# A change to a kernel

A Trainium2 kernel in raw Bass. Each change is traced through the code before it is run; then its result is given, and at the end why.

## The inputs

From the reference program:

~~~python
kernel_name = 'mk_gnn_ffn_d2_gnn_r32_024f51'
~~~

The reference program's inputs, by name, type and shape:

~~~text
x: float32 [3125, 256]
src: int32 [50000]
dst: int32 [50000]
edge_attr_32: float32 [50000, 32]
L0_gnn_We0: float32 [32, 64]
L0_gnn_be0: float32 [64]
L0_gnn_We1: float32 [32, 64]
L0_gnn_be1: float32 [64]
L0_gnn_Wo0: float32 [256]
L0_gnn_bo0: float32 []
L0_gnn_Wo1: float32 [256]
L0_gnn_bo1: float32 []
L0_gnn_Wg0: float32 [256, 256]
L0_gnn_as0: float32 [4, 64]
L0_gnn_ad0: float32 [4, 64]
L0_gnn_Wge0: float32 [64, 256]
L0_gnn_ae0: float32 [4, 64]
L0_gnn_bg0: float32 [256]
L0_gnn_Wg1: float32 [256, 256]
L0_gnn_as1: float32 [1, 256]
L0_gnn_ad1: float32 [1, 256]
L0_gnn_Wge1: float32 [64, 256]
L0_gnn_ae1: float32 [1, 256]
L0_gnn_bg1: float32 [256]
L0_ffn_gate_w: float32 [256, 8]
L0_ffn_gate_b: float32 [8]
L0_ffn_w1: float32 [8, 256, 1024]
L0_ffn_b1: float32 [8, 1024]
L0_ffn_w2: float32 [8, 1024, 256]
L0_ffn_b2: float32 [8, 256]
L1_gnn_lin_w: float32 [1, 256]
L1_gnn_lin_b: float32 [1]
L1_ffn_W_fx: float32 [256, 512]
L1_ffn_b_fx: float32 [512]
L1_ffn_W_x: float32 [256, 512]
L1_ffn_b_x: float32 [512]
L1_ffn_W_slice: float32 [64, 64]
L1_ffn_b_slice: float32 [64]
L1_ffn_W_q: float32 [64, 64]
L1_ffn_W_k: float32 [64, 64]
L1_ffn_W_v: float32 [64, 64]
L1_ffn_W_out: float32 [512, 256]
L1_ffn_b_out: float32 [256]
L1_ffn_temperature: float32 [1, 8, 1, 1]
~~~

## The kernel

This version passes the check below. Parts that the changes do not touch are left out, as marked.

~~~python
from contextlib import ExitStack
import concourse.bass as bass
from concourse import mybir
P = 128
N, E, D = 3125, 50000, 256
NB = -(-N // P)
NP = NB * P
ET = -(-(-(-E // P)) // 14) * 14
RING = 140
PAIRS = ET // 2
QUADS, HELD = ET // 4, RING // 4
FLIGHT = 8
# ... lines 13 to 23 left out
NE, CAP, SLOTS, FF = 8, -(-5 * N // (4 * 8)), 512, 1024
HOPS = 5
SH, SD, SG = 8, 64, 64
# ... lines 27 to 30 left out
def after(count):
    return count + 1
class Linked:
    def __init__(self, eng, sem, base=0):
        self.eng, self.sem, self.base, self.n = eng, sem, base, 0
    def __call__(self, instruction):
        self.n += 1
        instruction.then_inc(self.sem, 1)
        self.eng.wait_ge(self.sem, after(self.base + self.n))
class Space:
# ... lines 41 to 50 left out
        for sem in self.sems:
            self.nc.gpsimd.sem_inc(sem, 1)
    def sb(self, name, shape, dt=F32):
        return self.ctx.enter_context(self.nc.sbuf_tensor(f"{self.tag}_{name}", shape, dt))
    def ps(self, name, shape=(P, 512), dt=F32):
        return self.ctx.enter_context(self.nc.psum_tensor(f"{self.tag}_{name}", list(shape), dt))
    def sem(self, name):
        self.sems.append(self.nc.alloc_semaphore(f"{self.tag}_{name}"))
        return self.sems[-1]
# ... lines 60 to 100 left out
def graph_tables(nc, g, io):
    with ExitStack() as ctx:
# ... lines 103 to 111 left out
        total, upto = s.sb("total", [P, NB]), s.sb("upto", [P, NB])
# ... lines 113 to 116 left out
        counted, summed, table, rooted = s.sem("counted"), s.sem("summed"), s.sem("table"), s.sem("rooted")
# ... lines 118 to 127 left out
        with s.block() as block:
# ... lines 129 to 140 left out
            def _(dve):
# ... lines 142 to 172 left out
                dve.wait_ge(summed, after(1))
# ... lines 174 to 205 left out
                nc.vector.reciprocal(g.dis[:, :], t1[:, :]).then_inc(table, 1)
# ... lines 207 to 211 left out
            def _(pe):
                pe.wait_ge(hot, after(1))
                nc.tensor.matmul(hist[:, 0:NB], zero16[:, :], oh_high[:, 0, :], start=True, stop=False,
                                 skip_group_check=True)
# ... lines 216 to 222 left out
                nc.tensor.matmul(hist[:, 0:NB], zero16[:, :], oh_high[:, 0, :], start=False, stop=True,
                                 skip_group_check=True).then_inc(counted, 1)
# ... lines 225 to 227 left out
                nc.tensor.matmul(prefix[:, 64:64 + NB], g.ones[:, :], g.indeg[:, :], start=True,
                                 stop=True).then_inc(summed, 1)
# ... lines 230 to 236 left out
def load_rows(eng, x, rows, came):
    for c, sem in enumerate(came):
        part = slice(c * ROWS_PART, (c + 1) * ROWS_PART)
        eng.dma_start(x[:, part, :], rows.rearrange("(b p) d -> p b d", p=P)[:, part, :]).then_inc(sem, 16)
def rows_sems(s):
    return [s.sem(f"rows{c}") for c in range(NB // ROWS_PART)]
class Norm:
# ... lines 244 to 248 left out
    def on_vector(self, dve, sem, x, came=()):
        for b in range(NB):
            if came and b % ROWS_PART == 0:
                dve.wait_ge(came[b // ROWS_PART], after(16))
            dve.bn_stats(self.stats[:, b, :], x[:, b, :]).then_inc(sem, 1)
        dve.wait_ge(sem, after(NB))
        link = Linked(dve, sem, NB)
        for b in range(NB):
            last = dve.bn_aggr(self.pair[:, b, :], self.stats[:, b, :])
# ... lines 258 to 265 left out
    def on_scalar(self, act):
        act.wait_ge(self.varied, after(1))
        act.activation(self.root[:, :], self.var[:, :], ACT.Sqrt).then_inc(self.rooted, 1)
def pairs(eng, body):
    with eng.Fori(0, NB // 2) as j:
        body(((2 * j, 0, j), (2 * j + 1, 1, j)))
    if NB % 2:
        body(((NB - 1, 0, NB // 2),))
def lagged(eng, step, ahead=1):
# ... lines 275 to 283 left out
def project_nodes(nc, g, io, layer, x_in, normalise):
# ... lines 285 to 287 left out
    with ExitStack() as ctx:
# ... lines 289 to 305 left out
        fed, t_done, t_copied, m_done, m_read, stored, kept = (
            [s.sem(f"{n}{i}") for i in range(2)]
            for n in ("fed", "t_done", "t_copied", "m_done", "m_read", "stored", "kept"))
        summed, tabled = (s.sem(n) for n in ("summed", "tabled"))
        nm = lambda n: io[f"L0_gnn_{n}{layer}"]
        with s.block() as block:
            @block.sync
            def _(sp):
# ... lines 314 to 319 left out
                def body(blocks):
                    for b, i, j in blocks:
                        sp.wait_ge(m_read[i], after(j + 1))
                        sp.dma_start(g.hx_rows[bass.ds(b * P, P), :], full[i][:, :]).then_inc(stored[i], 16)
                pairs(sp, body)
                sp.wait_ge(tabled, after(1))
                for i, turns in ((0, -(-NB // 2)), (1, NB // 2)):
                    sp.wait_ge(stored[i], after(16 * turns))
                    if normalise:
                        sp.wait_ge(kept[i], after(16 * turns))
            @block.vector
            def _(dve):
# ... lines 332 to 344 left out
                def feed(b, i, j):
                    dve.wait_ge(t_done[i], after(j))
                    if normalise:
                        dve.wait_ge(kept[i], after(16 * j))
# ... lines 349 to 369 left out
                dve.tensor_copy(g.node_d[:, :, 0:H], sums[:, :, H:2 * H]).then_inc(summed, 1)
            @block.scalar
            def _(act):
                if normalise:
                    norm.on_scalar(act)
                def body(blocks):
                    for b, i, j in blocks:
                        act.wait_ge(t_done[i], after(j + 1))
                        act.wait_ge(m_done[i], after(j))
                        act.activation(xt[i][:, :, :].rearrange("p k n -> p (k n)"), turned[i][:, 0:2 * P],
                                       ACT.Copy).then_inc(t_copied[i], 1)
                        if normalise:
                            act.wait_ge(fed[i], after(j + 1))
                            act.dma_start(g.x_norm[bass.ds(b * P, P), :], xs[i][:, :]).then_inc(kept[i], 16)
                pairs(act, body)
                act.wait_ge(summed, after(1))
                act.activation(g.small_sb[:, :, 4], sums[:, :, 2 * H], ACT.Exp, bias=bo[:, 0:1]).then_inc(tabled, 1)
            @block.tensor
            def _(pe):
                pe.wait_ge(wready, after(1))
                def turn(b, i, j):
# ... lines 391 to 406 left out
def edge_terms(s, g, io, banks):
    GROUPS = 4
    LOADS = 7
    WIDE = 448
    PER = EP // GROUPS
    ROUNDS = PER // WIDE
# ... lines 413 to 425 left out
    came = [s.sem(f"e_came{c}") for c in range(LOADS)]
    upped, act_hid, dve_hid, downed, copied = (s.sem(n) for n in ("upped", "act_hid", "dve_hid", "downed", "copied"))
    cols = lambda r: slice(r * WIDE, (r + 1) * WIDE)
    def on_sync(sp):
# ... lines 430 to 437 left out
        for c in range(LOADS):
            sp.dma_start(ea[:, c * PART:(c + 1) * PART], io["edge_attr"][:, c * PART:(c + 1) * PART]).then_inc(came[c], 16)
        sp.wait_ge(copied, after(ROUNDS))
# ... lines 441 to 444 left out
        link = Linked(dve, linked)
# ... lines 446 to 465 left out
    def on_scalar(act):
        for r in range(ROUNDS):
            act.wait_ge(upped, after(r + 1))
            if r >= 2:
                act.wait_ge(downed, after(r - 1))
            act.activation(hid[0][r % 2], up[0][:, 0:WIDE], ACT.Relu, bias=be[:, 0:1]).then_inc(act_hid, 1)
            act.activation(hid[1][r % 2], up[1][:, 0:WIDE], ACT.Relu, bias=be[:, 0:1]).then_inc(act_hid, 1)
    def on_tensor(pe):
        pe.wait_ge(ready, after(1))
        def hidden(r):
            if r % (ROUNDS // LOADS) == 0:
                pe.wait_ge(came[r // (ROUNDS // LOADS)], after(16))
# ... lines 478 to 481 left out
        def outcome(r):
            if r >= 2:
                pe.wait_ge(copied, after(r - 1))
            for k in range(GROUPS):
                mm = pe.matmul(down[r % 2][k * ED:(k + 1) * ED, 0:WIDE], v[:, :], hid[k][r % 2], start=True, stop=True,
                               skip_group_check=True)
# ... lines 488 to 495 left out
        pe.wait_ge(copied, after(ROUNDS))
    def over(eng):
        eng.wait_ge(stored, after(16 * GROUPS))
    return {"sync": on_sync, "vector": on_vector, "scalar": on_scalar, "tensor": on_tensor, "over": over}
class Gather:
    AHEAD = ((60, 70, 70, 70), (34, 42, 46, 58))
    def __init__(self, nc, ctx, g, layer):
        s = Space(nc, ctx, f"gat{layer}")
        self.g, self.sent = g, 0
        self.upto = self.AHEAD[layer]
        self.ring = s.sb("ring", [P, RING, ROW])
        self.came = [s.pool_sem(f"came{k}") for k in range(FLIGHT)]
        self.in_order, self.freed = s.sem("in_order"), s.sem("freed")
        s.arm()
    def on_gpsimd(self, pool, upto):
        for q in range(self.sent, upto):
            if q >= FLIGHT:
                pool.wait_ge(self.came[q % FLIGHT], 32 * (q // FLIGHT))
            if q >= RING // 2:
                pool.wait_ge(self.freed, after(q // 2 - HELD + 1))
            for t in (2 * q, 2 * q + 1):
# ... lines 517 to 519 left out
                ).then_inc(self.came[q % FLIGHT], 16)
        self.sent = upto
    def on_sync(self, sp):
        for q in range(PAIRS):
            sp.wait_ge(self.came[q % FLIGHT], 32 * (q // FLIGHT + 1))
            if q % 2:
                sp.sem_inc(self.in_order, 1)
def lookup(nc, g, layer):
    H = HEADS[layer]
    V = H + 1
    WIDE = V * NB
    GRP = (4, 7)[layer]
    CHUNK = 28
    CHUNKS = ET // CHUNK
    PER = CHUNK // GRP
    BANKS = 6
    assert ET % CHUNK == 0 and CHUNK % GRP == 0 and GRP * WIDE <= 512
    with ExitStack() as ctx:
# ... lines 538 to 549 left out
        value, rest = s.sb("value", [P, V, NB]), s.sb("rest", [P, V, NB])
        bank = [s.ps(f"bank{i}") for i in range(BANKS)]
        numbered, linked, tabled, masked, hotted, looked, multed, picked = (
            s.sem(n) for n in ("numbered", "linked", "tabled", "masked", "hotted", "looked", "multed", "picked"))
        came, high_came = [s.sem(f"came{i}") for i in range(2)], s.sem("high_came")
        flat = lambda t: t[:, :, :].rearrange("p v b -> p (v b)")
        out = g.per_edge[:, :, 0:V] if H == 4 else g.per_edge[:, :, 0:8:4]
        with s.block() as block:
            @block.sync
            def _(sp):
                sp.dma_start(high, g.src_high.rearrange("(p j) -> p j", p=P)).then_inc(high_came, 16)
                for c in range(CHUNKS):
                    if c >= 2:
                        sp.wait_ge(hotted, after(c - 1))
                    sp.dma_start(low[c % 2], across(g.src_low[c * CHUNK * P:(c + 1) * CHUNK * P], CHUNK * P)
                                 ).then_inc(came[c % 2], 16)
# ... lines 566 to 572 left out
            def _(dve):
# ... lines 574 to 579 left out
                dve.tensor_tensor(pieces[:, 2, :], flat(rest), pieces[:, 1, :], ALU.subtract).then_inc(tabled, 1)
                dve.wait_ge(numbered, after(2))
                def spread(c):
                    dve.wait_ge(came[c % 2], after(16 * (c // 2 + 1)))
# ... lines 584 to 617 left out
            def _(pe):
                pe.wait_ge(tabled, after(1))
                for n in range(ET // GRP):
# ... lines 621 to 625 left out
                    for k in range(GRP):
                        j = n * GRP + k - c * CHUNK
                        for piece in range(3):
                            mm = pe.matmul(bank[n % BANKS][:, k * WIDE:(k + 1) * WIDE], hot[c % 2][:, j * P:(j + 1) * P],
                                           pieces[:, piece, :], start=(piece == 0), stop=(piece == 2),
                                           skip_group_check=True)
                    mm.then_inc(looked, 1)
def counts(nc, g, io):
    with ExitStack() as ctx:
        s = Space(nc, ctx, "cnt")
        BANKS = 4
# ... lines 637 to 651 left out
        summed, read, stored = ([s.sem(f"{n}{i}") for i in range(2)] for n in ("summed", "read", "stored"))
# ... lines 653 to 655 left out
        with s.block() as block:
            @block.sync
            def _(sp):
                edges["sync"](sp)
                with sp.Fori(0, NW // 2) as j:
                    for i in range(2):
                        sp.wait_ge(read[i], after(j + 1))
                        sp.dma_start(g.count_rows[bass.ds((2 * j + i) * P, P), :], out[i][:, :]).then_inc(stored[i], 16)
# ... lines 664 to 670 left out
            def _(dve):
# ... lines 672 to 697 left out
                for w in range(NW):
                    last = visit(first, w, lambda: last_pair(dve, w))
# ... lines 700 to 704 left out
            def _(act):
# ... lines 706 to 715 left out
                def evict(w):
                    i, j = w % 2, w // 2
                    act.wait_ge(summed[i], after(j + 1))
                    act.wait_ge(stored[i], after(16 * j))
                    act.activation(out[i][:, :].rearrange("p (n c) -> p n c", n=BANKS), whole[i][:, :, 0:COLS],
                                   ACT.Copy).then_inc(read[i], 1)
                first = 0
                for w in range(NW):
                    act.activation(nodes[:, w % 2, :], minus_half[:, :], ACT.Identity, bias=minus_first[:, w:w + 1]
                                   ).then_inc(numbered_a, 1)
                    last = last_pair(act, w)
# ... lines 727 to 736 left out
            def _(pe):
# ... lines 738 to 742 left out
                for w in range(NW):
                    i, j = w % 2, w // 2
                    pe.wait_ge(read[i], after(j))
                    for n in range(BANKS):
                        pe.matmul(acc[i][n][:, 0:1], zero16[:, 0:P], zero16[:, 0:1], start=True, stop=False,
                                  skip_group_check=True)
                    last = last_pair(pe, w)
# ... lines 750 to 759 left out
                    for n in range(BANKS):
                        mm = pe.matmul(acc[i][n][:, 0:1], zero16[:, 0:P], zero16[:, 0:1], start=False, stop=True,
                                       skip_group_check=True)
                    mm.then_inc(summed[i], 1)
                    first = last
def edge_weights(nc, g, io, layer):
# ... lines 766 to 768 left out
    with ExitStack() as ctx:
# ... lines 770 to 773 left out
        before, here, tail = dsts[:, 0:ET], dsts[:, ET:], dsts[:, :].bitcast(F32)
# ... lines 775 to 794 left out
        with s.block() as block:
            @block.sync
            def _(sp):
                sp.dma_start(before, io["dst_after"][0:EP].rearrange("(p j) -> p j", p=P)).then_inc(loaded, 16)
                sp.dma_start(here, io["dst_after"][1:EP + 1].rearrange("(p j) -> p j", p=P)).then_inc(loaded, 16)
# ... lines 800 to 812 left out
            def _(pool):
# ... lines 814 to 817 left out
                for b in range(NB):
                    pool.indirect_dma_start(
                        out=ends[:, b, :], out_offset=None, in_=g.edge_scan,
                        in_offset=bass.IndirectOffsetOnAxis(ap=g.seg_end[:, b:b + 1], axis=0)).then_inc(gathered, 16)
# ... lines 822 to 931 left out
def aggregate(nc, g, io, layer, out_dram):
    H = HEADS[layer]
    F = D // H
    R = H * (F + 1)
    SLOTS3 = 3
    with ExitStack() as ctx:
# ... lines 938 to 948 left out
        summed, read, finished, consts, linked, zeroed, self_made, turned_up = (
            s.sem(n) for n in ("summed", "read", "finished", "consts", "linked", "zeroed", "self_made", "turned_up"))
# ... lines 951 to 957 left out
        with s.block() as block:
# ... lines 959 to 965 left out
            def _(act):
# ... lines 967 to 972 left out
                def make_self(b):
                    act.wait_ge(loaded[b % SLOTS3], after(16 * n_loads * (b // SLOTS3 + 1)))
                    if b >= 2:
                        act.wait_ge(summed, after(b - 1))
# ... lines 977 to 997 left out
                for i in range(2):
                    act.wait_ge(stored[i], after(16 * TURNS[i]))
            @block.vector
            def _(dve):
# ... lines 1002 to 1039 left out
                def finish(b):
# ... lines 1041 to 1043 left out
                    dve.wait_ge(summed, after(b + 1))
                    dve.wait_ge(stored[i], after(16 * (b // 2)))
                    link(dve.reciprocal(inv[i][:, :], sums[:, :, F]))
                    if layer:
# ... lines 1048 to 1050 left out
                        dve.sem_inc(read, 1)
                    else:
                        link(dve.tensor_tensor(heads(y[i][:, :]), sums[:, :, 0:F],
                                               inv[i][:, :].unsqueeze(2).to_broadcast([P, H, F]), ALU.mult))
                        dve.sem_inc(read, 1)
                        dve.tensor_tensor(y[i][:, :], y[i][:, :], base, ALU.add).then_inc(finished, 1)
                first = 0
                last = visit(first, 0, False, lambda: last_quad(dve, 0))
                for b in range(NB):
# ... lines 1060 to 1065 left out
                    if b + 1 < NB:
                        first, last = last, visit(last, b + 1, False, lambda: last_quad(dve, b + 1))
                finish(NB - 1)
            @block.tensor
            def _(pe):
                pe.wait_ge(zeroed, after(1))
                first = 0
                for b in range(NB):
                    sums = acc[b % 2][:, 0:R]
                    if b >= 2:
                        pe.wait_ge(read, after(b - 1))
                    pe.wait_ge(self_made, after(H * (b + 1)))
                    pe.matmul(sums, g.ident[:, :], looped[b % 2][:, :], start=True, stop=False, skip_group_check=True)
                    last = last_quad(pe, b)
                    with pe.Fori(first, last + 1) as q:
                        rows = at(ring, q % HELD) if layer else at(msg, (q + b) % 2)
                        for k in range(2):
                            pe.wait_ge(ready[k], after(q + b + 1))
                            for n in range(2):
                                t = (2 * k + n) * (ROW if layer else R)
                                mm = pe.matmul(sums, oh[k][:, n, :], rows[:, t:t + R], start=False, stop=False,
                                               skip_group_check=True)
                            mm.then_inc(used[k], 1)
                    pe.matmul(acc[b % 2][:, 0:1], zero[:, :], zero[:, 0:1], start=False, stop=True,
                              skip_group_check=True).then_inc(summed, 1)
                    first = last
LOADS = 5
def load_counts(eng, g):
    part = NB // LOADS
    for c, sem in enumerate(g.counts_came):
# ... lines 1096 to 1098 left out
def count_themselves(dve, g):
    for b in range(NB):
# ... lines 1101 to 1103 left out
        last = dve.tensor_tensor(own, own, g.ident[:, :], ALU.add).then_inc(g.themselves, 1)
    dve.wait_ge(g.themselves, after(NB))
def route(nc, g, io):
    with ExitStack() as ctx:
# ... lines 1108 to 1113 left out
        logits, hot, number, work, before = (cube(n) for n in ("logits", "hot", "number", "work", "before"))
# ... lines 1115 to 1124 left out
        fed, t_done, t_copied, m_done, m_read, kept = ([s.sem(f"{n}{i}") for i in range(2)] for n in (
            "fed", "t_done", "t_copied", "m_done", "m_read", "kept"))
        flat = lambda c: c[:, :, :].rearrange("p b e -> p (b e)")
        with s.block() as block:
# ... lines 1129 to 1144 left out
            def _(dve):
# ... lines 1146 to 1148 left out
                def feed(b, i, j):
                    dve.wait_ge(t_done[i], after(j))
                    dve.wait_ge(kept[i], after(j))
# ... lines 1152 to 1161 left out
                wide = lambda t: t[:, :].unsqueeze(2).to_broadcast([P, NB, NE])
# ... lines 1163 to 1195 left out
                dve.wait_ge(kept[0], after(-(-NB // 2)))
                dve.wait_ge(kept[1], after(NB // 2))
                dve.sem_inc(placed, 1)
            @block.scalar
            def _(act):
                norm.on_scalar(act)
                load_counts(act, g)
                def body(blocks):
                    for b, i, j in blocks:
                        act.wait_ge(t_done[i], after(j + 1))
                        act.wait_ge(m_done[i], after(j))
                        act.activation(xt[i][:, :, :].rearrange("p k n -> p (k n)"), turned[i][:, 0:2 * P],
                                       ACT.Copy).then_inc(t_copied[i], 1)
                    for b, i, j in blocks:
                        act.activation(at(x, b), xs[i][:, :], ACT.Copy).then_inc(kept[i], 1)
# ... lines 1211 to 1214 left out
            def _(pe):
                pe.wait_ge(loaded, after(32))
                def turn(b, i, j):
# ... lines 1218 to 1237 left out
def experts(nc, g, io):
    KF = FF // P
    Q = SLOTS // P
    with ExitStack() as ctx:
# ... lines 1242 to 1250 left out
        turned = [s.ps(f"turned{i}") for i in range(2)]
        down = [s.ps(f"down{q}") for q in range(Q)]
# ... lines 1253 to 1262 left out
        one = lambda ap, e: ap[bass.ds(e, 1)].rearrange("a p k f -> (a p) k f")
        def by_parity(eng, body):
            with eng.Fori(0, NE // 2) as j:
                body(2 * j, 0, j)
                body(2 * j + 1, 1, j)
        with s.block() as block:
            @block.sync
            def _(sp):
                sp.dma_start(b1[:, :, :], io["L0_ffn_b1"].rearrange("e (p c) -> p e c", p=P)).then_inc(b_in, 16)
                sp.wait_ge(b_in, after(16))
                def body(e, i, j):
                    sp.wait_ge(t_done, after(2 * Q * e))
                    sp.dma_start(rows[:, :, :], one(in_d, e)).then_inc(rows_in, 16)
                    sp.wait_ge(u_done, after(KF * e))
                    sp.dma_start(w1[i][:, :, :], one(w1_d, e)).then_inc(w1_in[i], 16)
                    sp.wait_ge(d_chunk, after(KF * e))
                    sp.dma_start(w2[:, :, :], one(w2_d, e)).then_inc(w2_in, 16)
                    sp.wait_ge(d_read, after(Q * e))
                    sp.dma_start(b2[:, :], b2_d[bass.ds(e, 1), :].to_broadcast([P, D])).then_inc(b_in, 16)
                by_parity(sp, body)
            @block.gpsimd
            def _(pool):
                with pool.Fori(0, NE) as e:
# ... lines 1286 to 1290 left out
            def _(dve):
                with dve.Fori(0, NE) as e:
# ... lines 1293 to 1299 left out
            def _(act):
                act.wait_ge(b_in, after(16))
                with act.Fori(0, NE) as e:
# ... lines 1303 to 1306 left out
                    for c in range(KF):
# ... lines 1308 to 1312 left out
                        act.activation(hid[c % 2][:, :], up[c % 2][:, :], ACT.Relu,
                                       bias=b1[:, bass.ds(e, 1), c:c + 1].rearrange("p a f -> p (a f)")).then_inc(act_done, 1)
            @block.tensor
            def _(pe):
                pe.sem_inc(u_done, KF)
                def body(e, i, j):
                    pe.wait_ge(rows_in, after(16 * (e + 1)))
                    pe.wait_ge(t_copied, after(2 * e))
                    for k in range(2):
                        for q in range(Q):
                            pe.transpose(turned[k][:, q * P:(q + 1) * P], rows[:, q, k:D:2], g.ident[:, :]).then_inc(t_done, 1)
                    def first(c):
                        pe.wait_ge(act_done, after(KF * e + c - 1 if c >= 2 else KF * e))
                        for k in range(2):
                            mm = pe.matmul(up[c % 2][:, :], w1[i][:, k, c:FF:KF], xt[:, k, :], start=(k == 0), stop=(k == 1))
                        mm.then_inc(u_done, 1)
                    pe.wait_ge(t_copied, after(2 * (e + 1)))
                    pe.wait_ge(w1_in[i], after(16 * (j + 1)))
                    first(0)
                    for c in range(KF):
                        if c + 1 < KF:
                            first(c + 1)
                        if c == 0:
                            pe.wait_ge(w2_in, after(16 * (e + 1)))
                            pe.wait_ge(d_read, after(Q * e))
                        pe.wait_ge(act_done, after(KF * e + c + 1))
                        for q in range(Q):
                            mm = pe.matmul(down[q][:, 0:D], hid[c % 2][:, q * P:(q + 1) * P], w2[:, c, :],
                                           start=(c == 0), stop=(c == KF - 1), skip_group_check=True)
                        mm.then_inc(d_chunk, 1)
                by_parity(pe, body)
class Gate:
    def __init__(self, s):
        self.w, self.bias, self.junk = s.sb("w", [P, D]), s.sb("bias", [P, 1]), s.sb("junk", [P, D])
        self.h, self.rest = s.sb("h", [P, D]), s.sb("rest", [P, D])
        self.parts = [s.sb(f"parts{i}", [P, 3, D], BF16) for i in range(2)]
        self.dot, self.gate = s.sb("dot", [P, 2]), s.sb("gate", [P, 2])
# ... lines 1350 to 1356 left out
    def on_vector(self, dve, link, i, turn, dis, acc_out, acc_in, came=None):
# ... lines 1358 to 1361 left out
        link(dve.tensor_scalar(hi, self.h[:, :], dis, None, ALU.mult))
        link(dve.scalar_tensor_tensor(self.rest[:, :], self.h[:, :], dis, hi, ALU.mult, ALU.subtract))
        link(dve.tensor_copy(mid, self.rest[:, :]))
        dve.tensor_tensor(low, self.rest[:, :], mid, ALU.subtract).then_inc(self.split[i], 1)
        dve.wait_ge(self.gated[i], after(turn + 1))
        if came:
            dve.wait_ge(*came)
        link(dve.scalar_tensor_tensor(acc_out, self.h[:, :], self.gate[:, i:i + 1], acc_in, ALU.mult, ALU.add))
        dve.sem_inc(self.added[i], 1)
    def on_scalar(self, act, i, turn):
        act.wait_ge(self.dotted[i], after(turn + 1))
        act.activation(self.gate[:, i:i + 1], self.dot[:, i:i + 1], ACT.Sigmoid,
                       bias=self.bias[:, 0:1]).then_inc(self.gated[i], 1)
TURNS = (-(-NB // 2), NB // 2)
def hop_parts(g, parity, b):
    return g.hop_parts[bass.ds(parity * NP + b * P, P), :]
def combine_start(nc, g, io):
# ... lines 1379 to 1381 left out
    WIDE = PART * D // PIECES
    TURN = 3
    MAX32 = 3.4028234663852886e38
    with ExitStack() as ctx:
# ... lines 1386 to 1390 left out
        h, rest, junk = [y[1][:, i, :] for i in range(TURN)], [y[1][:, TURN + i, :] for i in range(2)], y[0][:, 0, :]
        split = [s.sb(f"split{i}", [P, 3, D], BF16) for i in range(TURN)]
        dot, gate, less = s.sb("dot", [P, NB]), s.sb("gate", [P, NB]), s.sb("less", [P, NB])
# ... lines 1394 to 1399 left out
        kept, saved = [s.sem(f"kept{i}") for i in range(TURN)], s.sem("saved")
        came_by = [s.pool_sem(f"came{c}") for c in range(parts)]
        with s.block() as block:
            @block.sync
            def _(sp):
# ... lines 1405 to 1407 left out
                for b in range(NB):
                    sp.wait_ge(parted, after(b + 1))
                    sp.dma_start(hop_parts(g, 0, b), split[b % TURN][:, :, :].rearrange("p n d -> p (n d)")
                                 ).then_inc(kept[b % TURN], 16)
                    if b:
                        sp.wait_ge(added, after(b))
                        sp.dma_start(g.x_gcn[(b - 1) * P:b * P, :], x[:, b - 1, :]).then_inc(saved, 16)
                sp.wait_ge(added, after(NB))
                sp.dma_start(g.x_gcn[(NB - 1) * P:NB * P, :], x[:, NB - 1, :]).then_inc(saved, 16)
                for i in range(TURN):
                    sp.wait_ge(kept[i], after(16 * len(range(i, NB, TURN))))
                sp.wait_ge(saved, after(16 * NB))
            @block.gpsimd
            def _(pool):
                for c in range(parts):
                    if c >= 2:
                        pool.wait_ge(done, after(c - 1))
                    for b in range(PART):
                        col = c * PART + b
                        pool.indirect_dma_start(
                            out=y[c % 2][:, b, :], out_offset=None, in_=g.expert_out,
                            in_offset=bass.IndirectOffsetOnAxis(ap=g.slot_out[:, col:col + 1], axis=0)
                        ).then_inc(came_by[c], 16)
            @block.vector
            def _(dve):
# ... lines 1433 to 1453 left out
                for b in range(NB):
                    last = dve.bn_aggr(norm.pair[:, b, :], norm.stats[:, b, :])
                link(last)
# ... lines 1457 to 1469 left out
                def gated_sum(b):
                    dve.wait_ge(gated, after(b + 1))
                    dve.scalar_tensor_tensor(x[:, b, :], h[b % TURN], gate[:, b:b + 1], x[:, b, :], ALU.mult,
                                             ALU.add).then_inc(added, 1)
                dot_of(0)
                for b in range(NB):
                    high, mid, low = (split[b % TURN][:, n, :] for n in range(3))
                    left = rest[b % 2]
# ... lines 1478 to 1480 left out
                    dve.scalar_tensor_tensor(left, h[b % TURN], g.dis[:, b:b + 1], high, ALU.mult,
# ... lines 1482 to 1489 left out
                    dve.tensor_tensor(low, left, mid, ALU.subtract).then_inc(parted, 1)
                gated_sum(NB - 1)
            @block.scalar
            def _(act):
                for c in range(parts):
                    act.wait_ge(came_by[c], 16 * PART)
                    for b in range(PART):
                        col = c * PART + b
                        act.activation(y[c % 2][:, b, :], y[c % 2][:, b, :], ACT.Copy,
                                       scale=g.share[:, col:col + 1]).then_inc(shared, 1)
                norm.on_scalar(act)
                act.wait_ge(scaled, after(1))
                act.wait_ge(given, after(32))
                def gate_of(b):
                    act.wait_ge(dotted, after(b + 1))
                    act.activation(gate[:, b:b + 1], dot[:, b:b + 1], ACT.Sigmoid, bias=bias[:, 0:1]).then_inc(gated, 1)
                for b in range(NB):
                    if b >= TURN:
                        act.wait_ge(added, after(b - TURN + 1))
                        act.wait_ge(kept[b % TURN], after(16 * (b // TURN)))
                    act.activation(h[b % TURN], x[:, b, :], ACT.Identity, scale=norm.rstd[:, b:b + 1],
                                   bias=less[:, b:b + 1]).then_inc(normed, 1)
                    if b:
                        gate_of(b - 1)
                    act.wait_ge(normed, after(b + 1))
                    act.activation(split[b % TURN][:, 0, :], h[b % TURN], ACT.Copy,
                                   scale=g.dis[:, b:b + 1]).then_inc(top, 1)
# ... lines 1517 to 1533 stand in the diff
                def load(k, c):
                    pool.dma_start(hs[:, c * CHUNK:(c + 1) * CHUNK, :],
                                   g.hop_parts[bass.ds((k % 2) * NP + c * CHUNK * P, CHUNK * P), :].rearrange(
                                       "(b p) d -> p b d", p=P)).then_inc(here[c], 16)
                for c in range(NB // CHUNK):
                    load(0, c)
# ... lines 1540 to 1546 stand in the diff
                            pool.sem_inc(passed, 1)
                        load(k + 1, c)
            @block.sync
            def _(sp):
# ... lines 1551 to 1568 stand in the diff
            @block.vector
            def _(dve):
# ... lines 1571 to 1612 stand in the diff
        s = Space(nc, ctx, "swt")
        wx, wxt = s.sb("wx", [P, 2, HW]), s.sb("wxt", [P, 2, 4, P])
        wsl = s.sb("wsl", [P, SG])
        bx, bxw = s.sb("bx", [SD, SH]), s.sb("bxw", [SD, SH, P])
        bsl, inv_t = s.sb("bsl", [P, SG]), s.sb("inv_t", [P, SH])
        turn = [s.ps(f"turn{k}") for k in range(2)]
        both = [s.ps(f"both{o}") for o in range(2)]
        bias_ps = s.ps("bias_ps")
        loaded, linked, turned, copied, ready, folded = (
            s.sem(n) for n in ("loaded", "linked", "turned", "copied", "ready", "folded"))
        nm = lambda n: io[f"L1_ffn_{n}"]
        with s.block() as block:
            @block.sync
            def _(sp):
                sp.dma_start(a.x[:, :, :], g.x_gcn.rearrange("(b p) d -> p b d", p=P)).then_inc(loaded, 16)
                sp.dma_start(wx[:, :, :], nm("W_x").rearrange("(p k) n -> p k n", p=P)).then_inc(loaded, 16)
                for o in range(2):
                    sp.dma_start(wsl[o * SD:(o + 1) * SD, :], nm("W_slice")).then_inc(loaded, 16)
                with nc.allow_non_contiguous_dma(reason="512 numbers"):
                    sp.dma_start(bx[:, :], nm("b_x").rearrange("(h d) -> d h", h=SH)).then_inc(loaded, 16)
                sp.dma_start(bsl[:, :], across(nm("b_slice"), SG)).then_inc(loaded, 16)
                sp.dma_start(inv_t[:, :], across(nm("temperature").rearrange("a h b c -> (a h b c)"), SH)).then_inc(loaded, 16)
            @block.gpsimd
            def _(pool):
                pool.iota(a.valid[:, :], pattern=[[P, NB]], base=0, channel_multiplier=1,
                          allow_small_or_imprecise_dtypes=True).then_inc(ready, 1)
            @block.vector
            def _(dve):
# ... lines 1641 to 1649 left out
                for k in range(2):
                    link(dve.tensor_copy(wxt[:, k, :, :].rearrange("p m n -> p (m n)"), turn[k][:, :]))
# ... lines 1652 to 1665 left out
            def _(pe):
                pe.wait_ge(loaded, after(16 * 7))
                for k in range(2):
                    for m in range(4):
                        mm = pe.transpose(turn[k][:, m * P:(m + 1) * P], wx[:, k, m * P:(m + 1) * P], g.ident[:, :])
# ... lines 1671 to 1682 left out
def slice_tokens(nc, g, a, io):
    HW = SH * SG
    with ExitStack() as ctx:
# ... lines 1686 to 1692 left out
        turned, flipped = s.ps("turned"), s.ps("flipped")
        lg = [s.ps(f"lg{i}") for i in range(2)]
        tok = [s.ps(f"tok{m}") for m in range(4)]
        bn, linked, summed, zeroed = s.sem("bn"), s.sem("linked"), s.sem("summed"), s.sem("zeroed")
# ... lines 1697 to 1701 left out
        wide = lambda t: t[:, :].unsqueeze(2).to_broadcast([P, SH, SG])
        with s.block() as block:
            @block.vector
            def _(dve):
# ... lines 1706 to 1713 left out
                def step(block, following):
# ... lines 1715 to 1721 left out
                    link(dve.tensor_tensor(w, w, wide(peak), ALU.subtract))
# ... lines 1723 to 1728 left out
                    link(dve.tensor_tensor(w, w, wide(total), ALU.mult))
# ... lines 1730 to 1732 left out
                dve.wait_ge(summed, after(1))
# ... lines 1734 to 1736 left out
            def _(act):
                norm.on_scalar(act)
# ... lines 1739 to 1754 left out
            def _(pe):
                pe.wait_ge(zeroed, after(2))
                for m in range(4):
                    pe.matmul(tok[m][:, 0:D + 1], zero[:, :], a.x[:, 0:2, :].rearrange("p b d -> p (b d)")[:, 0:D + 1],
                              start=True, stop=False, skip_group_check=True)
# ... lines 1760 to 1770 left out
                def step(block, following):
# ... lines 1772 to 1779 left out
                    for m in range(4):
                        mm = pe.matmul(tok[m][:, 0:D + 1], sw[i][:, m * P:(m + 1) * P], xs[i][:, :], start=False,
                                       stop=False, skip_group_check=True)
# ... lines 1783 to 1785 left out
                for m in range(4):
                    mm = pe.matmul(tok[m][:, 0:P], zero[:, :], zero[:, :], start=False, stop=True, skip_group_check=True)
                mm.then_inc(summed, 1)
def slice_attention(nc, g, a, io):
    with ExitStack() as ctx:
# ... lines 1791 to 1799 left out
        A, B, C, Dd = (s.ps(n) for n in "ABCD")
        O = [s.ps(f"O{m}") for m in range(4)]
# ... lines 1802 to 1804 left out
        wide = lambda t: t[:, :].unsqueeze(2).to_broadcast([SG, SH, SG])
        with s.block() as block:
# ... lines 1807 to 1814 left out
            def _(dve):
# ... lines 1816 to 1838 left out
                link(dve.tensor_tensor(at_[:, :, :], at_[:, :, :], wide(peak), ALU.subtract))
# ... lines 1840 to 1843 left out
                link(dve.tensor_tensor(at_[:, :, :], at_[:, :, :], wide(peak), ALU.mult))
# ... lines 1845 to 1894 left out
def slice_output(nc, g, a, io, out):
    with ExitStack() as ctx:
# ... lines 1897 to 1903 left out
        with s.block() as block:
            @block.sync
            def _(sp):
                sp.dma_start(bias[:, :], across(io["L1_ffn_b_out"], D)).then_inc(loaded, 16)
                def body(blocks):
                    for b, i, j in blocks:
                        sp.wait_ge(made[i], after(j + 1))
                        sp.dma_start(out[bass.ds(b * P, P), :], y[i][:, :]).then_inc(stored[i], 16)
                pairs(sp, body)
                for i in range(2):
                    sp.wait_ge(stored[i], after(16 * TURNS[i]))
            @block.scalar
            def _(act):
                def body(blocks):
                    for b, i, j in blocks:
                        act.wait_ge(done[i], after(j))
                        act.activation(now[i][:, :], at(a.swt, b), ACT.Copy).then_inc(copied[i], 1)
                pairs(act, body)
            @block.tensor
            def _(pe):
                def body(blocks):
                    for b, i, j in blocks:
                        pe.wait_ge(copied[i], after(j + 1))
                        pe.wait_ge(made[i], after(j))
                        for m in range(4):
                            mm = pe.matmul(acc[i][:, 0:D], now[i][:, m * P:(m + 1) * P], a.v2[:, m, :], start=(m == 0),
                                           stop=(m == 3))
                        mm.then_inc(done[i], 1)
                pairs(pe, body)
            @block.vector
            def _(dve):
                dve.wait_ge(loaded, after(16))
                def body(blocks):
                    for b, i, j in blocks:
                        link = Linked(dve, linked, b)
                        dve.wait_ge(done[i], after(j + 1))
                        dve.wait_ge(stored[i], after(16 * j))
                        link(dve.tensor_tensor(y[i][:, :], acc[i][:, 0:D], bias[:, :], ALU.add))
                        dve.tensor_tensor(y[i][:, :], y[i][:, :], at(a.x, b), ALU.add).then_inc(made[i], 1)
                pairs(dve, body)
def main_program(nc, io, out):
    with ExitStack() as whole:
# ... lines 1946 to 1955 left out
        g.ident, g.count, g.ones = g.sb("ident", [P, P]), g.sb("count", [P, P]), g.sb("ones", [P, P])
        g.tri_upto, g.tri_below = g.sb("tri_upto", [P, P]), g.sb("tri_below", [P, P])
        g.dis, g.share = g.sb("dis", [P, NB]), g.sb("share", [P, NB])
# ... lines 1959 to 1961 left out
        with ExitStack() as counted:
# ... lines 1963 to 1988 left out
            g.counts = counted.enter_context(nc.sbuf_tensor("counts", [P, NB, NP], F16))
            held = Space(nc, counted, "cls")
            g.counts_came, g.themselves = [held.sem(f"came{c}") for c in range(LOADS)], held.sem("themselves")
# ... lines 1992 to 2029 left out
~~~

## The check

Each version is built for the chip and then run in the instruction-level simulator with its race detector on. The run must end, and the outputs must be finite and agree with the reference within bounds. A version can fail by a data race, a semaphore race, a deadlock, NaN or inf, wrong values, a read of memory that it has not written, or a refusal by the build. The simulator fills memory that was never written with NaN and refuses most reads of bytes that still belong to an earlier tile.

## Change 1, to the kernel above

~~~diff
--- before.py
+++ after.py
@@ -1517,17 +1517,28 @@
                 gate_of(NB - 1)
 def hops(nc, g, io):
     CHUNK = 5
+    TOGETHER = 3
+    ROUNDS = (NB - TOGETHER) // 2
+    OF_SET = (1 + ROUNDS, 1 + ROUNDS, 1)
+    assert (NB - TOGETHER) % 2 == 0 and TOGETHER == 3
     with ExitStack() as ctx:
         s = Space(nc, ctx, "hop")
         hs = s.sb("hs", [P, NB, 3 * D], BF16)
         acc = [s.sb(f"acc{i}", [P, D]) for i in range(2)]
         gate = Gate(s)
-        wide, narrow = ([s.ps(f"{n}{i}") for i in range(2)] for n in ("wide", "narrow"))
+        wide, slim = [s.ps(f"wide{i}") for i in range(TOGETHER)], [s.ps(f"narrow{i}") for i in range(2)]
+        narrow = [slim[i // 2][:, i % 2 * D:(i % 2 + 1) * D] for i in range(TOGETHER)]
         here = [s.pool_sem(f"here{c}") for c in range(NB // CHUNK)]
         read_last = [s.sem(f"read_last{c}") for c in range(NB // CHUNK - 1)]
         passed = s.sem("passed")
-        kept, saved, came, summed, read = ([s.sem(f"{n}{i}") for i in range(2)] for n in (
-            "kept", "saved", "came", "summed", "read"))
+        kept, saved, came = ([s.sem(f"{n}{i}") for i in range(2)] for n in ("kept", "saved", "came"))
+        summed, read = ([s.sem(f"{n}{i}") for i in range(TOGETHER)] for n in ("summed", "read"))
+        together = [(b, b % 2, b // 2, b, 0) for b in range(TOGETHER)]
+        def rest(eng, body, upto=ROUNDS):
+            with eng.Fori(0, upto) as j:
+                body(couple(j))
+        def couple(j):
+            return [(3 + 2 * j, 1, 1 + j, 0, 1 + j), (4 + 2 * j, 0, 2 + j, 1, 1 + j)]
         with s.block() as block:
             @block.gpsimd
             def _(pool):
@@ -1540,7 +1551,7 @@
                 with pool.Fori(0, HOPS - 1) as k:
                     for c in range(NB // CHUNK):
                         last = (c + 1) * CHUNK
-                        products = (read_last[c], k + 1) if last < NB else (summed[0], TURNS[0] * (k + 1))
+                        products = (read_last[c], k + 1) if last < NB else (summed[1], OF_SET[1] * (k + 1))
                         for done, count in (products, (kept[0], 16 * (TURNS[0] * k + (last + 1) // 2)),
                                             (kept[1], 16 * (TURNS[1] * k + last // 2))):
                             pool.wait_ge(done, after(count))
@@ -1551,18 +1562,20 @@
                 gate.load(sp, io)
                 with sp.Fori(0, HOPS) as k:
                     def body(blocks):
-                        for b, i, j in blocks:
+                        for b, i, j, bank, nth in blocks:
                             turn = k * TURNS[i] + j
                             sp.wait_ge(saved[i], after(16 * turn))
                             sp.dma_start(acc[i][:, :], g.x_gcn[bass.ds(b * P, P), :]).then_inc(came[i], 16)
-                        for b, i, j in blocks:
+                        for b, i, j, bank, nth in blocks:
                             turn = k * TURNS[i] + j
                             sp.wait_ge(gate.split[i], after(turn + 1))
                             sp.dma_start(hop_parts(g, (k + 1) % 2, b),
                                          gate.parts[i][:, :, :].rearrange("p n d -> p (n d)")).then_inc(kept[i], 16)
                             sp.wait_ge(gate.added[i], after(turn + 1))
                             sp.dma_start(g.x_gcn[bass.ds(b * P, P), :], acc[i][:, :]).then_inc(saved[i], 16)
-                    pairs(sp, body)
+                    body(together[0:2])
+                    body(together[2:3])
+                    rest(sp, body)
                 for i in range(2):
                     sp.wait_ge(kept[i], after(16 * TURNS[i] * HOPS))
                     sp.wait_ge(saved[i], after(16 * TURNS[i] * HOPS))
@@ -1571,42 +1584,58 @@
                 dve.wait_ge(gate.given, after(32))
                 with dve.Fori(0, HOPS) as k:
                     def body(blocks):
-                        for b, i, j in blocks:
+                        for b, i, j, bank, nth in blocks:
                             turn = k * TURNS[i] + j
                             link = Linked(dve, gate.linked, (Gate.LINKS + 3) * (k * NB + b))
                             dis = at(g.dis, b)
-                            dve.wait_ge(summed[i], after(turn + 1))
-                            link(dve.tensor_scalar(gate.h[:, :], narrow[i][:, 0:D], dis, None, ALU.mult))
+                            dve.wait_ge(summed[bank], after(k * OF_SET[bank] + nth + 1))
+                            link(dve.tensor_scalar(gate.h[:, :], narrow[bank], dis, None, ALU.mult))
                             for n in (1, 0):
-                                link(dve.scalar_tensor_tensor(gate.h[:, :], wide[i][:, n * D:(n + 1) * D], dis,
+                                link(dve.scalar_tensor_tensor(gate.h[:, :], wide[bank][:, n * D:(n + 1) * D], dis,
                                                               gate.h[:, :], ALU.mult, ALU.add))
-                            dve.sem_inc(read[i], 1)
+                            dve.sem_inc(read[bank], 1)
                             dve.wait_ge(kept[i], after(16 * turn))
                             gate.on_vector(dve, link, i, turn, dis, acc[i][:, :], acc[i][:, :],
                                            came=(came[i], after(16 * (turn + 1))))
-                    pairs(dve, body)
+                    body(together)
+                    rest(dve, body)
             @block.scalar
             def _(act):
                 act.wait_ge(gate.given, after(32))
                 with act.Fori(0, HOPS) as k:
-                    pairs(act, lambda blocks: [gate.on_scalar(act, i, k * TURNS[i] + j) for b, i, j in blocks])
+                    def body(blocks):
+                        for b, i, j, bank, nth in blocks:
+                            gate.on_scalar(act, i, k * TURNS[i] + j)
+                    body(together)
+                    rest(act, body)
             @block.tensor
             def _(pe):
                 with pe.Fori(0, HOPS) as k:
-                    def body(blocks):
-                        for b, i, j in blocks:
-                            pe.wait_ge(read[i], after(k * TURNS[i] + j))
+                    def products(bank, b, t):
+                        count = g.counts[:, t, bass.ds(b * P, P)]
+                        pe.matmul(wide[bank][:, :], count, hs[:, t, 0:2 * D], start=(t == 0), stop=(t == NB - 1),
+                                  skip_group_check=True)
+                        return pe.matmul(narrow[bank], count, hs[:, t, 2 * D:3 * D], start=(t == 0), stop=(t == NB - 1),
+                                         skip_group_check=True)
+                    for c in range(NB // CHUNK):
+                        pe.wait_ge(here[c], 16 * (k + 1))
+                        for b, i, j, bank, nth in together:
+                            if not c:
+                                pe.wait_ge(read[bank], after(k * OF_SET[bank] + nth))
+                            for t in range(c * CHUNK, (c + 1) * CHUNK):
+                                mm = products(bank, b, t)
+                            if c == NB // CHUNK - 1:
+                                mm.then_inc(summed[bank], 1)
+                    def body(blocks, last=False):
+                        for b, i, j, bank, nth in blocks:
+                            pe.wait_ge(read[bank], after(k * OF_SET[bank] + nth))
                             for t in range(NB):
-                                if t % CHUNK == 0:
-                                    pe.wait_ge(here[t // CHUNK], 16 * (k + 1))
-                                count = g.counts[:, t, bass.ds(b * P, P)]
-                                pe.matmul(wide[i][:, :], count, hs[:, t, 0:2 * D], start=(t == 0), stop=(t == NB - 1))
-                                mm = pe.matmul(narrow[i][:, 0:D], count, hs[:, t, 2 * D:3 * D], start=(t == 0),
-                                               stop=(t == NB - 1))
-                                if len(blocks) == 1 and t % CHUNK == CHUNK - 1 and t < NB - 1:
+                                mm = products(bank, b, t)
+                                if last and b == NB - 1 and t % CHUNK == CHUNK - 1 and t < NB - 1:
                                     mm.then_inc(read_last[t // CHUNK], 1)
-                            mm.then_inc(summed[i], 1)
-                    pairs(pe, body)
+                            mm.then_inc(summed[bank], 1)
+                    rest(pe, body, ROUNDS - 1)
+                    body(couple(ROUNDS - 1), True)
 def slice_weights(nc, g, a, io):
     HW = SH * SD
     with ExitStack() as ctx:
~~~

### Trace

1. The diff, in order.
- Constants: `TOGETHER = 3`, `ROUNDS = (NB - TOGETHER) // 2`, `OF_SET = (1 + ROUNDS, 1 + ROUNDS, 1)`.
- PSUM: three `wide` tensors, two `slim` tensors, and `narrow` as three column slices of `slim`.
- Semaphores: `summed` and `read` go from two to three each; `kept`, `saved`, `came` stay at two.
- Helpers: `together`, `rest`, `couple` yield tuples (b, i, j, bank, nth).
- gpsimd: the last chunk's wait moves from `summed[0]` to `summed[1]`.
- sync: blocks 0 and 1, then 2, then the couples.
- vector: waits and reads go by `bank`; `read[bank]` is incremented.
- scalar: same block order through `rest`.
- tensor: chunk-outer loop over three blocks, then couples, the last couple outside the loop; `skip_group_check=True` added.

2. Indices. `NB = -(-3125 // 128)` = 25, so `ROUNDS` = 11 and `OF_SET` = (12, 12, 1). `together` gives (0,0,0,0,0), (1,1,0,1,0), (2,0,1,2,0). `couple(0)` gives (3,1,1,0,1), (4,0,2,1,1); `couple(5)` gives (13,1,6,0,6), (14,0,7,1,6); `couple(10)` gives (23,1,11,0,11), (24,0,12,1,11). Parity i = b % 2 and j = b // 2 hold throughout, so `TURNS` = (13, 12) still counts them. Bank uses per hop are 12, 12, 1. These agree.

3. Does the reload of `hs` still wait for the last reader? Block 24 is in bank 1 with nth 11, and its `summed[1]` increment is number 12(k+1). The gpsimd line `(summed[1], OF_SET[1] * (k + 1))` asks for exactly that. For chunks 0 to 3, `read_last[c]` is incremented once per hop, under `if last and b == NB - 1`. The tensor engine's matmuls complete in program order, so earlier blocks have read the chunk too. The `here[c]` wait in the together phase covers all five chunks before the couples read them. This closes.

4. Can the new order hang? On sync, `body(together[0:2])` issues loads for 0 and 1, then waits split and added for 0 and 1. Block 2 then waits `saved[0]` at 16·(13k+1), which block 0's store supplies. Vector handles 0, 1, 2 in that order and waits `came[0]` at turn 1 for block 2, which sync issues after block 1 is stored. The couples follow in the same order on all engines. The tensor engine in hop k+1 waits `read[0]` at 12(k+1), and vector increments it 12 times per hop; `read[2]` goes once per hop. No cycle is seen.

5. Where do the three `narrow` slices lie? `s.ps` has default shape (P, 512) in fp32: 2048 bytes, one bank. `narrow[0]` is `slim[0][:, 0:256]`, `narrow[1]` is `slim[0][:, 256:512]`, `narrow[2]` is `slim[1][:, 0:256]`. Five banks are allocated here, which is within eight. `narrow[0]` and `narrow[1]` share one bank on all four quadrants. The old code gave each its own.

6. What do the start flags do in that bank? Tensor order at c = 0: block 0, t = 0 to 4, into `narrow[0]`, with `start=True` at t = 0. Then block 1, t = 0 to 4, into `narrow[1]`, again with `start=True` at t = 0. The Trainium skill's PSUM page states that a first_mm matmul clears the written bits of the whole 2 KiB bank on the quadrants it writes, data untouched. So block 1's t = 0 clears the bits of columns 0 to 255.
At c = 1, block 0, t = 5 has `start=False` and finds clear bits: it overwrites the sum of t = 0 to 4. From t = 6 on it accumulates. `narrow[0]` ends with t = 5 to 24 only.
The low part of block 0 loses a fifth of its products in each hop. `skip_group_check=True` leaves the bits as they are. The error concerns only the third, smallest bf16 piece of each number, so its size is roughly 2^-16 relative. That may well lie inside the output bounds.

7. That size matters: `parts` holds hi, mid and low as residuals of bf16 rounding, and columns `2 * D:3 * D` are the low ones. Step 6 is thus a real loss in one block of 25, yet a small one; wrong values beyond the check do not surely follow.

8. Who reads the shared bank while it is written? In the last chunk, the tensor engine finishes block 0 at t = 24 and does `mm.then_inc(summed[bank], 1)` on `summed[0]`. It goes straight on to block 1, t = 20 to 24: five matmuls into `narrow[1]`, interleaved with five into `wide[1]`. Vector has waited `summed[0]` at 12k+1 and now issues `tensor_scalar(gate.h[:, :], narrow[bank], ...)`, a read of `slim[0]` columns 0 to 255.
What orders this read against the writes to columns 256 to 511? The tensor engine's next wait on `read[0]` comes only at block 3. Block 1's wait on `read[1]` was passed at c = 0. Nothing orders them.

9. Do they meet in time? Vector's read follows at once on `summed[0]`, and the five remaining pairs stream 768 columns each, well over a microsecond in all. Overlap is expected in the first hop.
The couples repeat it: block 3 in bank 0 ends, vector reads `narrow[0]`, and the tensor engine writes block 4's `narrow[1]` for 25 matmuls, held only by `read[1]`. The reverse holds for block 5 in bank 0 against the read of block 4. The PSUM page says a tensor-engine write and a vector read in one bank and quadrant collide even at disjoint columns, and that semaphores must guard by bank. Here they guard by column slice.

10. Other accesses. `wide[0..2]` each have their own bank and one group at a time. `narrow[2]` is alone in `slim[1]`. Vector takes one PSUM operand per instruction: `narrow[bank]` or `wide[bank]`, with `gate.h` and `dis` in SBUF. The `Linked` base uses k·NB + b, and b still runs 0 to 24 in order. `gate.on_scalar` sees the same turns.

11. Weighing. Two faults come from `slim[0]`. The cleared bits surely drop products of block 0, but only in the low pieces, and show at the final comparison if at all. The bank conflict between vector's read of `narrow[0]` and the tensor engine's unguarded writes of `narrow[1]` arises in the first hop and in every couple, before any output is compared. The forecast is that the run stops on the PSUM bank conflict, with wrong values the alternative if conflicts are judged by bytes alone.

Verdict before the run: it fails with a data race (chance of passing: 8 in 100).

### Result

The version failed with a data race.

~~~text
PsumBankConflict: PSUM bank conflict (core 0): DVE READ(hop_narrow0) and the earlier PE WRITE(hop_narrow0) both use PSUM bank 3, partitions 0-31, and nothing orders them: the earlier instruction is PE instruction #7343 and engine DVE is only synchronized with PE instructions through #7333.
Prior Instruction I-36362 :  PE Matmult out=[dt.float32@hop_narrow0_set+256:[[512, 128], [1, 256]]] in=[dt.bfloat16@hop_hs_set+18944:[[19200, 128], [1, 256]], dt.float16@counts_set+76928:[[80000, 128], [1, 128]]] start_tensor_calc=False stop_tensor_calc=True tile_size=(128, 128) tile_position=(0, 0)  update:S[hop_summed1]++1
Current Instruction I-35845 : DVE TensorScalarPtr wait:S[hop_summed0]>=R[DVE_tmp_35842] out=[dt.float32@hop_h_set:[[256, 128], [1, 256]]] in=[dt.float32@hop_narrow0_set:[[512, 128], [1, 256]], dt.float32@all_dis_set:[[25, 128], [1, 1]]] op0=AluOpType.mult reverse0=False op1=AluOpType.bypass reverse1=False apply_transpose=False is_tensor_scalar_addr=False is_scalar_tensor_tensor=False is_tensor_tensor_scan=False negate_second_output=False  update:S[hop_linked]++1
~~~

## Trying a fix

Step 8 found it. PE #7343 is block 1's t = 24 write at `hop_narrow0` +256, ten matmuls after #7333, block 0's last, the latest covered by DVE's wait on `hop_summed0`. Separate banks cure this, the couples' conflicts and step 6's cleared bits; waits would leave step 6.

~~~diff
--- before.py
+++ after.py
@@ -1527,6 +1527,6 @@
         acc = [s.sb(f"acc{i}", [P, D]) for i in range(2)]
         gate = Gate(s)
-        wide, slim = [s.ps(f"wide{i}") for i in range(TOGETHER)], [s.ps(f"narrow{i}") for i in range(2)]
-        narrow = [slim[i // 2][:, i % 2 * D:(i % 2 + 1) * D] for i in range(TOGETHER)]
+        wide, slim = ([s.ps(f"{n}{i}") for i in range(TOGETHER)] for n in ("wide", "narrow"))
+        narrow = [slim[i][:, 0:D] for i in range(TOGETHER)]
         here = [s.pool_sem(f"here{c}") for c in range(NB // CHUNK)]
         read_last = [s.sem(f"read_last{c}") for c in range(NB // CHUNK - 1)]
~~~

Each `narrow` now has a bank to itself, reused only behind `read[bank]`, so neither the read nor another group's start flag meets a foreign write. The count rises to six banks of eight; `experts` already takes two `turned`, four `down` and likely two `up`, so the space should be free. The new hop order has not run past this stop, so a hidden fault in its later counts is the remaining risk; steps 3 and 4 make it small. Chance of passing: 90 in 100.

The patched version passed the check.

The run bears out that the conflict is gone and the new hop order, its counts and six banks hold; the patched version was not run on a chip. The patch cures the fault: each accumulator has its own bank, so blocks still overlap and no wait is added. It gives up only the packing of two `narrow` slices into one bank. The cleared bits cannot recur, though no run showed what they did to the outputs.

## Why change 1 failed

The deciding rule is in the Trainium skill's PSUM page: two engines on one bank and quadrant need ordering, even at disjoint columns. In the original kernel each parity had a `narrow` bank to itself, and `pe.wait_ge(read[i], ...)` held the next writes to that bank until vector had read it. A chip would be harmed when the accesses overlap: that page reports an error status and wrong data read.

The trace in hindsight. Steps 8 and 9 decided it, and they hold. Recounted, the couples, `OF_SET` of 12, 12, 1 and the five banks of the failing version agree with the code.

Step 6's remark that `skip_group_check=True` takes away a builder complaint rests on a guess.

The failing run settles that conflicts are judged by bank, the doubt left in step 11. The second fault, `narrow[0]` losing t = 0 to 4, follows from the PSUM rule of step 6; its effect on the outputs was not run.

To carry over. When a change packs two PSUM accumulators into one bank on the same quadrants, check by bank and quadrant that every access of another engine to one is ordered against the tensor engine's writes to the other, and that interleaved groups do not clear each other's written bits with `start=True`.
